# A change to a kernel

A Trainium2 kernel in raw Bass. Each change is traced through the code before it is run; then its result is given, and at the end why.

## The inputs

From the reference program:

~~~python
kernel_name = 'mk_gnn_resnorm_d1_gnn_r8_53576c'
_drawn_inputs = setup_inputs
def setup_inputs(seed: int=0):
    np.random.seed(seed)
    _w = jnp.asarray
    def _rec_inputs():
        import jax
        import jax.numpy as jnp
        _gk = jax.random.key(seed)
        x = -0.0003713 + 1 * jax.random.normal(jax.random.fold_in(_gk, 1), (6250, 128), jnp.float32)
        src = jax.random.randint(jax.random.fold_in(_gk, 2), (200000,), 0, 6250, jnp.int32)
        dst = jnp.minimum((6250 * jax.random.uniform(jax.random.fold_in(_gk, 3), (200000,)) ** 2.0).astype(jnp.int32), 49999)
        _o = jnp.argsort(dst, stable=True)
        src = src[_o]
        dst = dst[_o]
        edge_attr_128 = 2.93046e-05 + 1.00006 * jax.random.normal(jax.random.fold_in(_gk, 12), (200000, 128), jnp.float32)
        return (x, src, dst, edge_attr_128)
    x, src, dst, edge_attr_128 = _rec_inputs()
    def _L0_gnn_setup():
        import jax, jax.numpy as jnp
        import numpy as np
        N = 12500
        E = 80000
        V_IN = 128
        U_IN = 64
        HID = 128
        B = 128
        key = jax.random.key(seed)
        ks = jax.random.split(key, 9)
        x = jax.random.normal(ks[0], (N, V_IN), dtype=jnp.float32)
        edge_index = jax.random.randint(ks[1], (2, E), 0, N, dtype=jnp.int64)
        edge_attr = jax.random.normal(ks[2], (E, HID), dtype=jnp.float32)
        u = jax.random.normal(ks[3], (B, U_IN), dtype=jnp.float32)
        batch = jnp.sort(jax.random.randint(ks[4], (N,), 0, B, dtype=jnp.int64))
        fan_in1 = V_IN + HID + U_IN
        W1 = jax.random.normal(ks[5], (fan_in1, HID), dtype=jnp.float32) / np.sqrt(fan_in1)
        b1 = jnp.zeros((HID,), dtype=jnp.float32)
        W2 = jax.random.normal(ks[6], (HID, HID), dtype=jnp.float32) / np.sqrt(HID)
        b2 = jnp.zeros((HID,), dtype=jnp.float32)
        return {'x': x, 'edge_index': edge_index, 'edge_attr': edge_attr, 'u': u, 'batch': batch, 'W1': W1, 'b1': b1, 'W2': W2, 'b2': b2}
    _L0_gnn_all = _L0_gnn_setup()
    _L0_gnn_in = {k: v for k, v in _L0_gnn_all.items() if k in ('u', 'W1', 'b1', 'W2', 'b2')}
    del _L0_gnn_all
    return {'x': x, 'src': src, 'dst': dst, 'edge_attr_128': edge_attr_128, 'L0_gnn_u': _L0_gnn_in['u'], 'L0_gnn_W1': _L0_gnn_in['W1'], 'L0_gnn_b1': _L0_gnn_in['b1'], 'L0_gnn_W2': _L0_gnn_in['W2'], 'L0_gnn_b2': _L0_gnn_in['b2']}
def setup_inputs(seed=0):
    import zlib
    import numpy as np
    out = dict(_drawn_inputs(seed))
    spreads = {'L0_gnn_b1': (0.0, 0.1), 'L0_gnn_b2': (0.0, 0.1)}
    factors = {}
    for name, (base, spread) in spreads.items():
        noise = np.random.default_rng([zlib.crc32(name.encode()), seed]).standard_normal(out[name].shape)
        drawn = base * np.exp(spread * noise) if base else spread * noise
        out[name] = jnp.asarray(drawn.astype(out[name].dtype))
    for name, factor in factors.items():
        out[name] = (out[name] * factor).astype(out[name].dtype)
    return out
~~~

## The kernel

This version passes the check below. Parts that the changes do not touch are left out, as marked.

~~~python
import concourse.bass as bass
from concourse import mybir
from contextlib import ExitStack
F32 = mybir.dt.float32
I32 = mybir.dt.int32
ALU = mybir.AluOpType
ACT = mybir.ActivationFunctionType
AX = mybir.AxisListType
P = 128
EPS = 1e-5
RUN = 6
HALVES = 2
HALF = P // HALVES
WIN = HALF * RUN
SPAN = 32
TILES = P // SPAN
WINS = TILES * HALVES
RUNS = TILES * RUN
STEP = WINS * WIN
COLS = 224
DENSE_COLS = 128
ROWS = 4
BLOCK = P * ROWS
LAP = 5
SLOTS = LAP
HOTS = LAP
AHEAD = 3
SETS = (0, 1, 0, 1, 1)
DENSE = 5 * LAP
TALL = 48
TURN = 3
JUDGE = 8
GROUPS = 2
SHARE = TILES // GROUPS
CHUNKS = 4
TURNS = SHARE * RUN // CHUNKS
WIDE = SHARE * RUN
FIRST = 128
def residual_gnn_layer(nc, x, dst, edge_attr, u, w1, b1, w2, b2, out):
    nodes, feats = x.shape
# ... lines 41 to 71 left out
    places = blocks + 1
    final = places - 1
    def start_of(i):
        return 0 if isinstance(i, int) and i == final else FIRST + (blocks - 1) * BLOCK - i * BLOCK
    def pieces_of(i, rows, home):
        at = start_of(i)
        if i == 0:
            more = at + top_rows * P
            mid = more + top_even
            return ((rows[at:more, :].rearrange("(p r) f -> p (r f)", r=top_rows), home(slice(0, P), 0, top_rows)),
                    (rows[more:mid, :], home(slice(0, top_even), top_rows, ROWS)),
                    (rows[mid:nodes, :], home(slice(top_even, top_parts), top_rows, ROWS)))
        if i == final:
            return ((rows[0:FIRST, :], home(slice(0, P), 0, 1)),)
        return ((rows[at:at + BLOCK, :].rearrange("(p r) f -> p (r f)", r=ROWS), home(slice(0, P), 0, ROWS)),)
    ctx = ExitStack()
    with ctx:
        def sb(name, shape, dt=F32):
            return ctx.enter_context(nc.sbuf_tensor(name, shape, dt))
        def pb(name, shape):
            return ctx.enter_context(nc.psum_tensor(name, shape, F32))
        def sem(name):
            return ctx.enter_context(nc.semaphore(name))
# ... lines 95 to 144 left out
        ones = sb("ones", [P, P])
        hot = [sb(f"hot{i}", [P, RUNS, SPAN]) for i in range(HOTS)]
        row_hot = [sb(f"row_hot{i}", [P, HALVES, COLS]) for i in range(HOTS)]
        rows = [sb(f"rows{i}", [P, HALVES, feats]) for i in range(2)]
        agg_t = sb("agg_t", [P, width])
        z = sb("z", [P, places, ROWS, feats])
        x_rows = sb("x_rows", [P, ROWS, feats])
        x_t = sb("x_t", [P, BLOCK])
        hid = sb("hid", [P, BLOCK])
        w1x = sb("w1x", [P, feats])
        w1a = sb("w1a", [P, feats])
        w1u = sb("w1u", [ufeats, feats])
        w2_sb = sb("w2_sb", [P, feats])
        u_col = sb("u_col", [ufeats, 1])
        u_row = sb("u_row", [1, ufeats])
        b1_row = sb("b1_row", [1, feats])
        bias = sb("bias", [P, 1])
        b2_row = sb("b2_row", [1, feats])
        b2_all = sb("b2_all", [P, feats])
        stats = sb("stats", [P, ROWS, 6])
        moments = sb("moments", [P, ROWS, 2])
        var_eps = sb("var_eps", [P, ROWS])
        rstd = sb("rstd", [P, ROWS])
        minus_half = sb("minus_half", [P, ROWS])
        rows_ps = [pb(f"rows_ps{i}", [P, HALVES, 512]) for i in range(2)]
        cols_ps = pb("cols_ps", [P, 512])
        turn_bank = pb("turn_bank", [P, BLOCK])
        hid_ps = pb("hid_ps", [P, BLOCK])
        y_bank = pb("y_bank", [P, BLOCK])
        y_ps = y_bank[:, :].rearrange("p (r f) -> p r f", r=ROWS)
        turn_ps = turn_bank[:, :].rearrange("p (r f) -> p r f", r=ROWS)
        ids_ps = [rows_ps[k // 2][:, k % 2, 0:TURNS * P].rearrange("p (r q) -> p r q", r=TURNS) for k in range(CHUNKS)]
        wide_parts = GROUPS * (held - DENSE)
        tile_ids_ps = [rows_ps[0][:, c, 0:RUN * HALF].rearrange("p (r q) -> p r q", r=RUN) for c in range(SHARE)]
        wide_ids_ps = [rows_ps[1][:, k, 0:RUN * wide_parts].rearrange("p (r q) -> p r q", r=RUN) for k in range(SHARE)]
        row_ps = cols_ps[:, 0:HALVES * held].rearrange("p (h s) -> p h s", h=HALVES)
        base_all_ps = y_bank[:, 0:held]
        base_col_ps = y_bank[:, held:held + 1]
        bad_ps = cols_ps[0:1, COLS:COLS + 1]
        b2_ps = turn_bank[:, 0:feats]
        bias_ps = turn_bank[:, feats:feats + 1]
        u_ps = turn_bank[0:ufeats, feats + 1:feats + 2]
        edges_in = [sem(f"edges_in{j}") for j in range(SLOTS)]
        rest_in = sem("rest_in")
        dst_in = sem("dst_in")
        first_in = sem("first_in")
        rest_ids_in = sem("rest_ids_in")
        x_in = sem("x_in")
        w_in = sem("w_in")
        u_in = sem("u_in")
        u_turned = sem("u_turned")
        u_made = sem("u_made")
        iota_made = sem("iota_made")
        ident_made = sem("ident_made")
# ... lines 199 to 212 left out
        rows_turned = sem("rows_turned")
        row_node_made = sem("row_node_made")
        bases_made = sem("bases_made")
        rest_hot_made = sem("rest_hot_made")
        rest_done = sem("rest_done")
        bias_made = sem("bias_made")
        b2_done = sem("b2_done")
        b2_made = sem("b2_made")
        hot_made = sem("hot_made")
        row_hot_made = sem("row_hot_made")
        level1_done = sem("level1_done")
        rows_copied = sem("rows_copied")
        level2_done = sem("level2_done")
        added = sem("added")
        x_zero = sem("x_zero")
        x_turned = sem("x_turned")
        x_copied = sem("x_copied")
        z_ready = sem("z_ready")
        hid_done = sem("hid_done")
        hid_made = sem("hid_made")
        y_done = sem("y_done")
        z_made = sem("z_made")
        rstd_made = sem("rstd_made")
        stats_made = sem("stats_made")
# ... lines 237 to 239 left out
        normed = sem("normed")
        out_stored = sem("out_stored")
        bad_counted = sem("bad_counted")
        bad_summed = sem("bad_summed")
# ... lines 244 to 251 left out
        block = ctx.enter_context(nc.Block())
        def rows_of(i):
            return 1 if isinstance(i, int) and i == final else ROWS
        def row(i, r):
            return z[:, bass.ds(i, 1), r, :].rearrange("p o f -> p (o f)")
        def ids_home(k, s0, s1):
            return edge_node[:, s0:(s1 if s1 >= 0 else None):-1, k::SHARE, :].rearrange("p s g r -> p r s g")
        def tall_ids_home(part):
            return edge_node[part, held - 1:TALL - 1:-1, :, :].rearrange("p s c r -> p (c r) s")
        def ids_home_again(k):
            c, r = k // 2, k % 2 * TURNS
            return edge_node[:, 1:steps, c::SHARE, r:r + TURNS].rearrange("p s g r -> p r s g")
        def by_steps(ids):
            return ids.rearrange("p r (s g) -> p r s g", g=GROUPS)
        def slot_turn(t):
            return t // SLOTS + 1
        def rest_parts(r):
            return P if r < rest_even else rest_more
        def general_if(eng):
            eng.wait_ge(plan_made, 1)
            return eng.value_load(plan[0:1, 0:1], min_val=0, max_val=1)
        weights = 6
        pieces = places + 2
        def x_landed(turns, i):
            return i * 16 + 16 * (turns * pieces + 3)
        @block.sync
        def _(sp):
            def load(t):
                if t >= TALL:
                    sp.dma_start(slots[:, t % SLOTS, :, :].rearrange("p c x -> p (c x)"), edge_tall[steps - 1 - t]).then_inc(edges_in[t % SLOTS], 16)
                elif t >= DENSE:
                    sp.dma_start(slots[:, t % SLOTS, :, :].rearrange("p (b c) x -> p b (c x)", b=GROUPS), edge_wide[steps - 1 - t]).then_inc(edges_in[t % SLOTS], 16)
                else:
                    sp.dma_start(slots[:, t % SLOTS, :, :], edge_steps[steps - 1 - t]).then_inc(edges_in[t % SLOTS], 16)
            def store(seq):
                i = seq % places
                sp.wait_ge(normed, seq + 1)
                for memory, home in pieces_of(i, out, lambda parts, r0, r1: z[parts, i, r0:r1, :].rearrange("p r f -> p (r f)")):
                    sp.dma_start(memory, home).then_inc(out_stored, 16)
            sp.dma_start(dst_int[:, 0:HALVES, :], dst_pairs[0]).then_inc(dst_in, 16)
            for t in range(SLOTS):
                load(t)
            for t in range(SLOTS, steps):
                sp.wait_ge(level1_done, t - SLOTS + 1)
                load(t)
            for i in range(final):
                store(i)
            plan_now = general_if(sp)
            with sp.If(plan_now < 1):
                store(final)
                sp.wait_ge(out_stored, 16 * pieces)
                sp.dma_start(first_int[:, :].rearrange("p (c r) -> p c r", c=TILES), dst_first_tiles).then_inc(first_in, 16)
                with sp.Fori(0, chunks) as c:
                    with sp.Fori(0, steps) as s:
                        sp.wait_ge(g_added, c * (steps + 1) + s + 1)
                        sp.dma_start(slots[:, 0, :, :], edge_steps[s]).then_inc(g_edges_in, 16)
                for i in range(places, 2 * places):
                    store(i)
                sp.wait_ge(out_stored, 2 * 16 * pieces)
            with sp.If(plan_now > 0):
                store(final)
            sp.wait_ge(out_stored, 16 * pieces)
        @block.gpsimd
        def _(pool):
            G = nc.gpsimd
            G.iota(iota_int[:, :], [[1, BLOCK]], base=0, channel_multiplier=0).then_inc(iota_made, 1)
            G.iota(part_int[:, :], [[0, 1]], base=0, channel_multiplier=1).then_inc(part_made, 1)
            G.iota(cap_int[:, :, :], [[-BLOCK, laps], [0, LAP]], base=FIRST + blocks * BLOCK - COLS, channel_multiplier=0).then_inc(caps_made, 1)
            G.memset(ones[:, :], 1.0).then_inc(ones_made, 1)
            pool.wait_ge(ones_made, 1)
            G.affine_select(out=ident[:, :], in_=ones[:, :], compare_op=ALU.is_equal, fill=0.0,
                            base=0, pattern=[[-1, P]], channel_multiplier=1).then_inc(ident_made, 1)
            G.memset(minus_half[:, :], -0.5).then_inc(half_made, 1)
            G.memset(x_rows[:, :, :], 0.0).then_inc(x_zero, 1)
            pieces_of_agg = [(at, min(at + BLOCK, width)) for at in range(0, width, BLOCK)]
            for a, b in pieces_of_agg[:blocks // 2]:
                G.memset(agg_t[:, a:b], 0.0)
            pool.wait_ge(local_made, SHARE)
            for a, b in pieces_of_agg[blocks // 2:]:
                done = G.memset(agg_t[:, a:b], 0.0)
            done.then_inc(agg_zero, 1)
            def bias_add(seq, i):
                m = rows_of(i)
                pool.wait_ge(x_turned, seq + 1)
                G.tensor_tensor(z[:, bass.ds(i, 1), 0:m, :].rearrange("p o r f -> p (o r) f"), x_rows[:, 0:m, :],
                                b2_all[:, :].unsqueeze(1).broadcast_to([P, m, feats]), ALU.add).then_inc(z_ready, 1)
            def reciprocal_deviation(seq, i):
                m = rows_of(i)
                pool.wait_ge(eps_added, seq + 1)
                if not (isinstance(seq, int) and seq == 0):
                    pool.wait_ge(normed, seq)
                G.tensor_tensor(rstd[:, 0:m], var_eps[:, 0:m], minus_half[:, 0:m], ALU.pow).then_inc(rstd_made, 1)
            pool.wait_ge(half_made, 1)
            pool.wait_ge(b2_made, 1)
            bias_add(0, 0)
            bias_add(1, 1)
            for i in range(places):
                reciprocal_deviation(i, i)
                if i + 2 < places:
                    bias_add(i + 2, i + 2)
            with pool.If(general_if(pool) < 1):
                pool.wait_ge(hid_done, places)
                G.memset(agg_t[:, :], 0.0).then_inc(agg_zero, 1)
                for i in range(places):
                    bias_add(places + i, i)
                    reciprocal_deviation(places + i, i)
        @block.scalar
        def _(act):
            A = nc.scalar
            def copy_ids(k):
                act.wait_ge(ids_turned, CHUNKS + k + 1)
                A.activation(ids_home_again(k), by_steps(ids_ps[k]), ACT.Copy).then_inc(ids_copied, 1)
            def copy_wide_ids(k):
                act.wait_ge(ids_turned, SHARE + k + 1)
                A.activation(ids_home(k, TALL - 1, DENSE - 1), by_steps(wide_ids_ps[k][:, :, tall_parts:]), ACT.Copy).then_inc(wide_ids_copied, 1)
            def copy_rows(t):
                i = SETS[t % LAP]
                act.wait_ge(level1_done, t + 1)
                if t >= 2:
                    act.wait_ge(level2_done, t - 1)
                A.activation(rows[i][:, :, :], rows_ps[i][:, :, 0:feats], ACT.Copy).then_inc(rows_copied, 1)
            def load_x(seq):
                if seq:
                    act.wait_ge(z_ready, seq)
                else:
                    act.wait_ge(x_zero, 1)
                for memory, home in pieces_of(seq % places, x, lambda parts, r0, r1: x_rows[parts, r0:r1, :].rearrange("p r f -> p (r f)")):
                    act.dma_start(home, memory).then_inc(x_in, 16)
            def copy_x(seq):
                i = seq % places
                m = {0: top_rows}.get(i, rows_of(i))
                act.wait_ge(x_turned, seq + 1)
                done = A.activation(x_t[:, 0:m * P].rearrange("f (p r) -> f r p", r=m), turn_ps[:, 0:m, :], ACT.Copy)
                if i == 0:
                    done = A.activation(x_t[:, m * P:BLOCK], turn_ps[:, m, :], ACT.Copy)
                done.then_inc(x_copied, 1)
            def relu(seq):
                i = seq % places
                m = {0: top_rows}.get(i, rows_of(i))
                act.wait_ge(hid_done, seq + 1)
                if seq:
                    act.wait_ge(y_done, seq)
                done = A.activation(hid[:, 0:m * P].rearrange("f (r p) -> f r p", r=m),
                                    hid_ps[:, 0:m * P].rearrange("f (p r) -> f r p", r=m), ACT.Relu, bias=bias[:, :])
                if i == 0:
                    done = A.activation(hid[:, m * P:BLOCK], hid_ps[:, m * P:BLOCK], ACT.Relu, bias=bias[:, :])
                done.then_inc(hid_made, 1)
            act.dma_start(dst_int[:, HALVES:2 * HALVES, :], dst_pairs[1]).then_inc(dst_in, 16)
            act.dma_start(u_row[:, :], u[0:1, :]).then_inc(u_in, 16)
            act.sem_inc(rows_copied, 2)
            act.dma_start(w1x[:, :], w1[0:feats, :]).then_inc(w_in, 16)
            act.dma_start(w1a[:, :], w1[feats:2 * feats, :]).then_inc(w_in, 16)
            act.dma_start(w1u[:, :], w1[2 * feats:2 * feats + ufeats, :]).then_inc(w_in, 16)
            act.dma_start(w2_sb[:, :], w2).then_inc(w_in, 16)
            act.dma_start(b1_row[:, :], b1.rearrange("(a c) -> a c", a=1)).then_inc(w_in, 16)
            act.dma_start(b2_row[:, :], b2.rearrange("(a c) -> a c", a=1)).then_inc(w_in, 16)
            act.dma_start(rest_int[:, 0:rest_even], dst_rest).then_inc(rest_ids_in, 16)
            act.dma_start(rest_int[0:rest_more, rest_even:rest_run], dst_more).then_inc(rest_ids_in, 16)
            act.dma_start(rest_slot[:, 0:rest_even * feats], edge_rest).then_inc(rest_in, 16)
            act.dma_start(rest_slot[0:rest_more, rest_even * feats:rest_run * feats], edge_more).then_inc(rest_in, 16)
            load_x(0)
            act.dma_start(first_int[:, :], dst_first).then_inc(first_in, 16)
            act.wait_ge(u_turned, 1)
            A.activation(u_col[:, :], u_ps, ACT.Copy).then_inc(u_made, 1)
            act.wait_ge(ids_turned, 1)
            A.activation(ids_home(0, DENSE - 1, -1), by_steps(tile_ids_ps[0][:, :, HALF - GROUPS * DENSE:]), ACT.Copy).then_inc(ids_copied, 1)
            for k in range(SHARE):
                copy_wide_ids(k)
            copy_rows(0)
            act.wait_ge(b2_done, 1)
            A.activation(bias[:, :], bias_ps, ACT.Copy).then_inc(bias_made, 1)
            A.activation(b2_all[:, :], b2_ps, ACT.Copy).then_inc(b2_made, 1)
            act.wait_ge(bias_made, 1)
            for lap in range(laps):
                for j in range(LAP):
                    t = lap * LAP + j
                    if t:
                        copy_rows(t)
                    if j == 1:
                        if lap:
                            relu(lap - 1)
                        copy_x(lap)
                    elif j == 3 and lap < final:
                        load_x(lap + 1)
            relu(final)
            with act.If(general_if(act) < 1):
                for k in range(CHUNKS):
                    copy_ids(k)
                load_x(places)
                for i in range(places, 2 * places):
                    copy_x(i)
                    if i + 1 < 2 * places:
                        load_x(i + 1)
                    relu(i)
        @block.vector
        def _(dve):
            V = nc.vector
            count = [0]
            def then(ins):
                count[0] += 1
                ins.then_inc(prep, 1)
                dve.wait_ge(prep, count[0])
            dve.sem_inc(z_made, 1)
            dve.wait_ge(iota_made, 1)
            V.tensor_copy(iota[:, :], iota_int[:, :]).then_inc(iota_made, 1)
# ... lines 457 to 489 left out
            V.tensor_tensor(row_src[:, :, :, :].rearrange("s h c j -> s c h j"), row_low[:, :, :].unsqueeze(3).broadcast_to([P, SHARE, HALVES, SPAN]),
                            iota[:, 0:SPAN].unsqueeze(1).unsqueeze(1).broadcast_to([P, SHARE, HALVES, SPAN]), ALU.add).then_inc(rows_made, 1)
            dve.wait_ge(ids_turned, SHARE)
            V.tensor_copy(ids_home(1, DENSE - 1, -1), by_steps(tile_ids_ps[1][:, :, HALF - GROUPS * DENSE:])).then_inc(ids_copied, 1)
            def make_rows():
                dve.wait_ge(base_spread, 1)
                V.tensor_copy(base_col[:, :], base_col_ps)
                then(V.tensor_copy(base_all[:, :], base_all_ps))
                dve.wait_ge(rows_turned, 1)
                V.tensor_copy(row_node[:, held, :], span_row[:, :].broadcast_to([P, HALVES]))
                V.tensor_tensor(row_node[:, held - 1::-1, :].rearrange("p s h -> p h s"), row_ps,
                                base_all[:, :].unsqueeze(1).broadcast_to([P, HALVES, held]), ALU.subtract).then_inc(row_node_made, 1)
                dve.wait_ge(row_node_made, 1)
            def make_hot(t, j):
# ... lines 504 to 508 left out
                V.tensor_tensor(hot[i][:, :, :],
                                edge_node[:, bass.ds(t, 1), :, :].rearrange("p o c r -> p (o c r)").unsqueeze(2).broadcast_to([P, RUNS, SPAN]),
                                iota[:, 0:SPAN].unsqueeze(1).broadcast_to([P, RUNS, SPAN]), ALU.is_equal).then_inc(hot_made, 1)
                if known and t == 0:
                    make_rows()
                V.tensor_tensor(row_hot[i][:, :, :],
                                row_node[:, bass.ds(t, 1), :].rearrange("p o h -> p (o h)").unsqueeze(2).broadcast_to([P, HALVES, COLS]),
                                iota[:, 0:COLS].unsqueeze(1).broadcast_to([P, HALVES, COLS]), ALU.is_equal).then_inc(row_hot_made, 1)
            def add(t, at, n):
                dve.wait_ge(level2_done, t + 1)
                dve.wait_ge(added, t + 1)
                cols = agg_t[:, bass.ds(at, n)]
                V.tensor_tensor(cols, cols, cols_ps[:, 0:n], ALU.add).then_inc(added, 1)
            def step_bases(t, n):
                return nc.values_load_multi_w_load_instructions(
                    bases[0:1, bass.ds(t, n)], engines=[dve.engine], min_val=0, max_val=nodes - 1,
                    skip_runtime_bounds_check_because="the vector engine keeps them in these bounds")[1]
            def residual(seq, i):
                m = rows_of(i)
                zs = z[:, bass.ds(i, 1), 0:m, :].rearrange("p o r f -> p (o r) f")
                dve.wait_ge(z_ready, seq + 1)
                dve.wait_ge(y_done, seq + 1)
                V.tensor_tensor(zs, zs, y_ps[:, 0:m, :], ALU.add).then_inc(z_made, 1)
            def variance(seq, i):
                m = rows_of(i)
                if not isinstance(seq, int):
                    dve.compute_val(seq + 1)
                    dve.compute_val(seq + 2)
                    dve.wait_ge(ids_copied, SHARE)
                dve.wait_ge(z_made, seq + 2)
                for r in range(m):
                    done = V.bn_stats(stats[:, r, :], row(i, r))
                done.then_inc(stats_made, 1)
                if not isinstance(seq, int):
                    dve.wait_ge(ids_copied, SHARE)
                dve.wait_ge(stats_made, seq + 1)
                for r in range(m):
                    done = V.bn_aggr(moments[:, r, :], stats[:, r, :])
                done.then_inc(moments_made, 1)
                dve.wait_ge(moments_made, seq + 1)
                V.tensor_scalar(var_eps[:, 0:m], moments[:, 0:m, 1], EPS, None, ALU.add).then_inc(eps_added, 1)
            def normalise(seq, i):
                m = rows_of(i)
                dve.wait_ge(rstd_made, seq + 1)
                for r in range(m):
                    done = V.tensor_scalar(row(i, r), row(i, r), moments[:, r, 0:1], rstd[:, r:r + 1], ALU.subtract, ALU.mult)
                done.then_inc(normed, 1)
            def turn_tall_ids(k):
                of = dst_local[0:SPAN, :, :].rearrange("s w e -> s (w e)").rearrange("s (p r) -> s r p", r=RUNS)
                b = k % GROUPS
                V.transpose(tall_ids[k * SPAN:(k + 1) * SPAN, :, :], of[:, :, b * SPAN:(b + 1) * SPAN]).then_inc(tall_turned, 1)
            def bring_tall_ids():
                dve.wait_ge(tall_turned, TILES)
                for g in range(GROUPS):
                    part = slice(g * HALF, (g + 1) * HALF)
                    V.tensor_copy(tall_ids_home(part), tall_ids[part, :, g:tall_parts:GROUPS]).then_inc(tall_home, 1)
                dve.wait_ge(tall_home, GROUPS)
            def judge():
# ... lines 567 to 580 left out
                then(V.tensor_reduce(rest_bad_count[:, :], rest_bad[:, :, :], AX.XY, ALU.add))
                V.tensor_reduce(bad_count[:, :], bad[:, :, :], AX.XY, ALU.add).then_inc(bad_counted, 1)
            def make_plan():
                then(V.tensor_tensor(late[:, :, :], steps_base[:, :].rearrange("p (l j) -> p l j", j=LAP), cap[:, :, :], ALU.is_gt))
                then(V.tensor_reduce(late_count[:, :], late[:, :, :], AX.XY, ALU.add))
                then(V.tensor_tensor(late_count[:, :], late_count[:, :], bad_total[:, :], ALU.add))
                V.tensor_scalar(plan[:, :], late_count[:, :], 0.0, None, ALU.is_equal).then_inc(plan_made, 1)
            def counts(lap):
                for j in range(-2, LAP + AHEAD + 1):
                    dve.compute_val(lap * LAP + j)
                for n in range(2):
                    dve.compute_val(lap + n)
                return step_bases(lap * LAP - 1, LAP)
# ... lines 594 to 630 left out
            V.tensor_tensor(rest_hot[:, :, :], rest_node[:, :].unsqueeze(2).broadcast_to([P, rest_run, SPAN]),
                            iota[:, 0:SPAN].unsqueeze(1).broadcast_to([P, rest_run, SPAN]), ALU.is_equal).then_inc(rest_hot_made, 1)
            V.memset(steps_base[:, held:steps], 0.0)
            then(V.tensor_copy(steps_base[:, held - 1::-1], base_all[0:1, :]))
# ... lines 635 to 637 left out
            dve.wait_ge(rest_done, 1)
            V.tensor_tensor(agg_t[:, 0:SPAN], agg_t[:, 0:SPAN], hid_ps[:, 0:SPAN], ALU.add).then_inc(added, 1)
            first_at = step_bases(0, LAP - 1)
            for t in range(LAP - 1):
# ... lines 642 to 650 left out
            def ending():
                one_lap(laps - 1, last_at, range(0, LAP - 1))
                add(held, 0, DENSE_COLS)
                residual(final, final)
                variance(final, final)
                normalise(final, final)
            def general():
# ... lines 658 to 666 left out
                with dve.Fori(0, chunks) as c:
                    cols = agg_t[:, bass.ds(c * BLOCK, BLOCK)]
                    made = c * (steps * RUNS + rest_run)
                    def add_sum(n, sums):
                        dve.wait_ge(g_hot_used, n)
                        V.tensor_tensor(cols, cols, hid_ps[:, 0:BLOCK], ALU.add).then_inc(g_added, 1)
                        dve.wait_ge(g_added, sums)
                    with dve.Fori(0, steps) as s:
                        for k in range(RUNS):
                            dve.wait_ge(g_hot_used, made + s * RUNS + (k + 1))
                            V.tensor_scalar(hot_n, iota[:, :], edge_node[:, bass.ds(s, 1), k // RUN, k % RUN], None, ALU.is_equal).then_inc(g_hot_made, 1)
                        add_sum(made + s * RUNS + (RUNS + 1), c * (steps + 1) + s + 2)
                    for k in range(rest_run):
                        dve.wait_ge(g_hot_used, made + (steps * RUNS + k + 1))
                        V.tensor_scalar(hot_n[0:rest_parts(k), :], iota[0:rest_parts(k), :], rest_node[0:rest_parts(k), k:k + 1], None, ALU.is_equal).then_inc(g_hot_made, 1)
                    add_sum(made + (steps * RUNS + rest_run + 1), c * (steps + 1) + (steps + 2))
                    V.tensor_scalar(iota[:, :], iota[:, :], float(BLOCK), None, ALU.add).then_inc(iota_made, 1)
                    dve.wait_ge(iota_made, c + 3)
                with dve.Fori(0, final) as i:
# ... lines 686 to 698 left out
        def _(pe):
            T = nc.tensor
            def turn_ids(k):
                c, r0 = k // 2, k % 2 * TURNS
                of = dst_local[:, HALVES * c:HALVES * (c + 1), :].rearrange("s h e -> s (h e)")
                for r in range(TURNS):
                    done = T.transpose(ids_ps[k][:, r, :], of[:, r0 + r::RUN], ident[:, :])
                done.then_inc(ids_turned, 1)
            def level1(t, lap, j):
# ... lines 708 to 712 left out
                for r in range(RUN):
                    for h in range(HALVES):
                        part = slice(h * HALF, (h + 1) * HALF)
                        for c in range(TILES):
                            done = T.matmul(rows_ps[i][c * SPAN:(c + 1) * SPAN, h, 0:feats], hot[j][part, c * RUN + r, :],
                                            slots[part, j, c, r * feats:(r + 1) * feats], start=(r == 0), stop=(r == RUN - 1),
                                            tile_position=(h * HALF, c * SPAN))
                done.then_inc(level1_done, 1)
            def level2(t, j, n):
                i = SETS[j]
                pe.wait_ge(rows_copied, t + 3)
                pe.wait_ge(row_hot_made, t + 1)
                pe.wait_ge(added, t + 1)
                for h in range(HALVES):
                    done = T.matmul(cols_ps[:, 0:n], rows[i][:, h, :], row_hot[j][:, h, 0:n], start=(h == 0), stop=(h == HALVES - 1))
                done.then_inc(level2_done, 1)
            def turn_x(seq, landed, in_laps):
                pe.wait_ge(x_in, landed)
                def more():
                    for r in range(1, ROWS):
                        T.transpose(turn_ps[:, r, :], x_rows[:, r, :], ident[:, :])
                if in_laps:
                    with pe.If(seq < final):
                        more()
                else:
                    more()
                T.transpose(turn_ps[:, 0, :], x_rows[:, 0, :], ident[:, :]).then_inc(x_turned, 1)
            def product1_x(seq, n):
                pe.wait_ge(x_copied, seq + 1)
                T.matmul(hid_ps[:, 0:n], w1x[:, :], x_t[:, 0:n], start=True, stop=False)
            def product1_agg(i, at):
                n = rows_of(i) * P
                T.matmul(hid_ps[:, 0:n], w1a[:, :], agg_t[:, bass.ds(at, n)], start=False, stop=True).then_inc(hid_done, 1)
            def product2(seq, i):
                pe.wait_ge(hid_made, seq + 1)
                pe.wait_ge(z_made, seq + 1)
                for r in range(rows_of(i)):
                    done = T.matmul(y_ps[:, r, :], hid[:, r * P:(r + 1) * P], w2_sb[:, :], start=True, stop=True)
                done.then_inc(y_done, 1)
            def counts(lap):
                pe.compute_val(lap * 16 + 16)
                for j in range(-1, LAP + 3):
                    pe.compute_val(lap * LAP + j)
                pe.compute_val(lap + 1)
            def one_lap(lap):
                counts(lap)
                for j in range(LAP):
# ... lines 760 to 768 left out
                    elif j == 1:
# ... lines 770 to 772 left out
                        with pe.If(lap == JUDGE + 1):
                            pe.wait_ge(bad_counted, 1)
                            T.matmul(bad_ps, bad_count[:, :], ones[:, 0:1], start=True, stop=False)
                            T.matmul(bad_ps, first_bad_count[:, :], ones[:, 0:1], start=False, stop=False)
                            T.matmul(bad_ps, rest_bad_count[:, :], ones[:, 0:1], start=False, stop=True).then_inc(bad_summed, 1)
                        level2(t - 1, j - 1, COLS)
                        turn_x(lap, lap * 16 + x_landed(0, 0), True)
                    elif j == 2:
                        with pe.If(lap > 0):
                            product2(lap - 1, lap - 1)
                        level2(t - 1, j - 1, COLS)
                        with pe.If(lap < final):
                            product1_x(lap, BLOCK)
                        with pe.If(lap > final - 1):
                            product1_x(lap, P)
                    elif j == 3:
                        level2(t - 1, j - 1, COLS)
            def first_products():
                pe.wait_ge(w_in, 16 * weights)
                pe.wait_ge(u_made, 1)
                T.matmul(bias_ps, w1u[:, :], u_col[:, :], start=True, stop=False)
                T.matmul(bias_ps, b1_row[:, :], ones[0:1, 0:1], start=False, stop=True)
                T.matmul(b2_ps, ones[0:1, :], b2_row[:, :], start=True, stop=True).then_inc(b2_done, 1)
                pe.wait_ge(rest_in, 32)
                pe.wait_ge(rest_hot_made, 1)
                for r in range(rest_run):
                    done = T.matmul(hid_ps[:, 0:SPAN], rest_slot[0:rest_parts(r), r * feats:(r + 1) * feats], rest_hot[0:rest_parts(r), r, :], start=(r == 0), stop=(r == rest_run - 1))
                done.then_inc(rest_done, 1)
                pe.wait_ge(row_node_made, 1)
                pe.wait_ge(b2_made, 1)
                pe.wait_ge(wide_ids_copied, SHARE)
            pe.wait_ge(ones_made, 1)
            pe.wait_ge(u_in, 16)
            T.matmul(u_ps, u_row[:, :], ones[0:1, 0:1], start=True, stop=True).then_inc(u_turned, 1)
            pe.wait_ge(ident_made, 1)
            for c in range(SHARE):
# ... lines 809 to 823 left out
            T.matmul(base_col_ps, first_of_pair[:, :], base[:, :], start=True, stop=True)
            T.matmul(base_all_ps, ones[:, :], base_diag[:, :], start=True, stop=True).then_inc(base_spread, 1)
            of = dst_local[0:wide_parts, :, :].rearrange("s w e -> s (w e)")
            for k in range(SHARE):
# ... lines 828 to 836 left out
            def general():
# ... lines 838 to 841 left out
                pe.wait_ge(plan_made, 1)
                pe.wait_ge(z_made, places + 1)
                T.matmul(hid_ps[0:1, 0:1], bad_count[:, :], ones[:, 0:1], start=True, stop=True).then_inc(g_hot_used, 1)
                with pe.Fori(0, chunks) as c:
                    made = c * (steps * RUNS + rest_run)
                    with pe.Fori(0, steps) as s:
                        pe.wait_ge(g_edges_in, (c * steps + s + 1) * 16)
                        pe.wait_ge(g_added, c * (steps + 1) + s + 1)
                        for k in range(RUNS):
                            pe.wait_ge(g_hot_made, made + s * RUNS + (k + 1))
                            T.matmul(hid_ps[:, 0:BLOCK], slots[:, 0, k // RUN, k % RUN * feats:(k % RUN + 1) * feats], hot_n,
                                     start=(k == 0), stop=(k == RUNS - 1)).then_inc(g_hot_used, 1)
                    pe.wait_ge(g_added, c * (steps + 1) + (steps + 1))
                    for k in range(rest_run):
                        pe.wait_ge(g_hot_made, made + (steps * RUNS + k + 1))
                        T.matmul(hid_ps[:, 0:BLOCK], rest_slot[0:rest_parts(k), k * feats:(k + 1) * feats], hot_n[0:rest_parts(k), :],
                                 start=(k == 0), stop=(k == rest_run - 1)).then_inc(g_hot_used, 1)
                pe.wait_ge(g_added, chunks * (steps + 1) + 1)
                with pe.Fori(0, final) as i:
                    turn_x(i + places, i * 16 + x_landed(1, 0), False)
                    product1_x(i + places, BLOCK)
                    product1_agg(i, start_of(i))
                    product2(i + places, i)
                turn_x(places + final, x_landed(1, final), False)
                product1_x(places + final, P)
                product1_agg(final, start_of(final))
                product2(places + final, final)
            with pe.If(general_if(pe) < 1):
                general()
_USED = ["x", "dst", "edge_attr_128", "L0_gnn_u", "L0_gnn_W1", "L0_gnn_b1", "L0_gnn_W2", "L0_gnn_b2"]
def kernel(**inputs):
    import numpy as np
    import concourse.bacc as bacc
    from concourse.bass_utils import run_bass_kernel_spmd
    nc = bacc.Bacc("TRN2", target_bir_lowering=False, num_devices=1)
    arrays, args = {}, []
    for name in _USED:
        a = np.ascontiguousarray(inputs[name])
        arrays[f"in_{name}"] = a
        args.append(nc.dram_tensor(f"in_{name}", a.shape, mybir.dt.from_np(a.dtype), kind="ExternalInput").ap())
    shape = np.asarray(inputs["x"]).shape
    args.append(nc.dram_tensor("out_0", shape, F32, kind="ExternalOutput").ap())
    residual_gnn_layer(nc, *args)
    done = run_bass_kernel_spmd(nc, [arrays], core_ids=[0])
    return done.results[0]["out_0"]
~~~

## The check

Each version is built for the chip and then run in the instruction-level simulator with its race detector on. The run must end, and the outputs must be finite and agree with the reference within bounds. A version can fail by a data race, a semaphore race, a deadlock, NaN or inf, wrong values, a read of memory that it has not written, or a refusal by the build. The simulator fills memory that was never written with NaN and refuses most reads of bytes that still belong to an earlier tile. The race detector takes semaphore waits and drains, with what follows from them, as order. Queue order serves between TensorE's matmuls and transposes, except in the row-tile case below; on another engine it does not order a compute instruction's write after an earlier compute instruction's read, whatever the distance. It also counts as data races, when nothing orders them, two engines on one PSUM bank and 32-partition quadrant, reads included; two matmuls from different row tiles of one tiling mode into one bank and quadrant; and two Pool instructions in which different Q7 cores both read or both write the same 16 partitions, the cores being counted from each operand's start partition. A wait on an engine's compute instruction covers its earlier compute instructions. Most reads of SBUF or PSUM bytes last written under another tensor's name are refused, padding included.

## Change 1, to the kernel above

~~~diff
--- before.py
+++ after.py
@@ -160,7 +160,7 @@
         b1_row = sb("b1_row", [1, feats])
         bias = sb("bias", [P, 1])
         b2_row = sb("b2_row", [1, feats])
-        b2_all = sb("b2_all", [P, feats])
+        b2_rows = sb("b2_rows", [1, ROWS, feats])
         stats = sb("stats", [P, ROWS, 6])
         moments = sb("moments", [P, ROWS, 2])
         var_eps = sb("var_eps", [P, ROWS])
@@ -181,7 +181,6 @@
         base_all_ps = y_bank[:, 0:held]
         base_col_ps = y_bank[:, held:held + 1]
         bad_ps = cols_ps[0:1, COLS:COLS + 1]
-        b2_ps = turn_bank[:, 0:feats]
         bias_ps = turn_bank[:, feats:feats + 1]
         u_ps = turn_bank[0:ufeats, feats + 1:feats + 2]
         edges_in = [sem(f"edges_in{j}") for j in range(SLOTS)]
@@ -216,7 +215,7 @@
         rest_hot_made = sem("rest_hot_made")
         rest_done = sem("rest_done")
         bias_made = sem("bias_made")
-        b2_done = sem("b2_done")
+        bias_done = sem("bias_done")
         b2_made = sem("b2_made")
         hot_made = sem("hot_made")
         row_hot_made = sem("row_hot_made")
@@ -227,7 +226,7 @@
         x_zero = sem("x_zero")
         x_turned = sem("x_turned")
         x_copied = sem("x_copied")
-        z_ready = sem("z_ready")
+        x_staged = sem("x_staged")
         hid_done = sem("hid_done")
         hid_made = sem("hid_made")
         y_done = sem("y_done")
@@ -322,7 +321,7 @@
             G.affine_select(out=ident[:, :], in_=ones[:, :], compare_op=ALU.is_equal, fill=0.0,
                             base=0, pattern=[[-1, P]], channel_multiplier=1).then_inc(ident_made, 1)
             G.memset(minus_half[:, :], -0.5).then_inc(half_made, 1)
-            G.memset(x_rows[:, :, :], 0.0).then_inc(x_zero, 1)
+            G.memset(z[:, 0, :, :], 0.0).then_inc(x_zero, 1)
             pieces_of_agg = [(at, min(at + BLOCK, width)) for at in range(0, width, BLOCK)]
             for a, b in pieces_of_agg[:blocks // 2]:
                 G.memset(agg_t[:, a:b], 0.0)
@@ -330,11 +329,6 @@
             for a, b in pieces_of_agg[blocks // 2:]:
                 done = G.memset(agg_t[:, a:b], 0.0)
             done.then_inc(agg_zero, 1)
-            def bias_add(seq, i):
-                m = rows_of(i)
-                pool.wait_ge(x_turned, seq + 1)
-                G.tensor_tensor(z[:, bass.ds(i, 1), 0:m, :].rearrange("p o r f -> p (o r) f"), x_rows[:, 0:m, :],
-                                b2_all[:, :].unsqueeze(1).broadcast_to([P, m, feats]), ALU.add).then_inc(z_ready, 1)
             def reciprocal_deviation(seq, i):
                 m = rows_of(i)
                 pool.wait_ge(eps_added, seq + 1)
@@ -342,18 +336,12 @@
                     pool.wait_ge(normed, seq)
                 G.tensor_tensor(rstd[:, 0:m], var_eps[:, 0:m], minus_half[:, 0:m], ALU.pow).then_inc(rstd_made, 1)
             pool.wait_ge(half_made, 1)
-            pool.wait_ge(b2_made, 1)
-            bias_add(0, 0)
-            bias_add(1, 1)
             for i in range(places):
                 reciprocal_deviation(i, i)
-                if i + 2 < places:
-                    bias_add(i + 2, i + 2)
             with pool.If(general_if(pool) < 1):
                 pool.wait_ge(hid_done, places)
                 G.memset(agg_t[:, :], 0.0).then_inc(agg_zero, 1)
                 for i in range(places):
-                    bias_add(places + i, i)
                     reciprocal_deviation(places + i, i)
         @block.scalar
         def _(act):
@@ -371,12 +359,16 @@
                     act.wait_ge(level2_done, t - 1)
                 A.activation(rows[i][:, :, :], rows_ps[i][:, :, 0:feats], ACT.Copy).then_inc(rows_copied, 1)
             def load_x(seq):
-                if seq:
-                    act.wait_ge(z_ready, seq)
-                else:
+                if seq == 0:
                     act.wait_ge(x_zero, 1)
-                for memory, home in pieces_of(seq % places, x, lambda parts, r0, r1: x_rows[parts, r0:r1, :].rearrange("p r f -> p (r f)")):
+                i = seq % places
+                for memory, home in pieces_of(i, x, lambda parts, r0, r1: z[parts, i, r0:r1, :].rearrange("p r f -> p (r f)")):
                     act.dma_start(home, memory).then_inc(x_in, 16)
+            def stage_x(seq):
+                i = seq % places
+                m = rows_of(i)
+                act.wait_ge(x_in, x_landed(seq // places, i))
+                A.activation(x_rows[:, 0:m, :], z[:, i, 0:m, :], ACT.Copy).then_inc(x_staged, 1)
             def copy_x(seq):
                 i = seq % places
                 m = {0: top_rows}.get(i, rows_of(i))
@@ -410,6 +402,7 @@
             act.dma_start(rest_slot[:, 0:rest_even * feats], edge_rest).then_inc(rest_in, 16)
             act.dma_start(rest_slot[0:rest_more, rest_even * feats:rest_run * feats], edge_more).then_inc(rest_in, 16)
             load_x(0)
+            load_x(1)
             act.dma_start(first_int[:, :], dst_first).then_inc(first_in, 16)
             act.wait_ge(u_turned, 1)
             A.activation(u_col[:, :], u_ps, ACT.Copy).then_inc(u_made, 1)
@@ -418,10 +411,11 @@
             for k in range(SHARE):
                 copy_wide_ids(k)
             copy_rows(0)
-            act.wait_ge(b2_done, 1)
+            act.wait_ge(bias_done, 1)
             A.activation(bias[:, :], bias_ps, ACT.Copy).then_inc(bias_made, 1)
-            A.activation(b2_all[:, :], b2_ps, ACT.Copy).then_inc(b2_made, 1)
+            A.activation(b2_rows[:, :, :], b2_row[:, :].unsqueeze(1).broadcast_to([1, ROWS, feats]), ACT.Copy).then_inc(b2_made, 1)
             act.wait_ge(bias_made, 1)
+            stage_x(0)
             for lap in range(laps):
                 for j in range(LAP):
                     t = lap * LAP + j
@@ -431,17 +425,19 @@
                         if lap:
                             relu(lap - 1)
                         copy_x(lap)
-                    elif j == 3 and lap < final:
-                        load_x(lap + 1)
+                    elif j == 3 and lap + 1 < final:
+                        load_x(lap + 2)
+                    elif j == 4 and lap < final:
+                        stage_x(lap + 1)
             relu(final)
             with act.If(general_if(act) < 1):
                 for k in range(CHUNKS):
                     copy_ids(k)
-                load_x(places)
+                act.wait_ge(out_stored, 16 * pieces)
                 for i in range(places, 2 * places):
+                    load_x(i)
+                    stage_x(i)
                     copy_x(i)
-                    if i + 1 < 2 * places:
-                        load_x(i + 1)
                     relu(i)
         @block.vector
         def _(dve):
@@ -526,7 +522,6 @@
             def residual(seq, i):
                 m = rows_of(i)
                 zs = z[:, bass.ds(i, 1), 0:m, :].rearrange("p o r f -> p (o r) f")
-                dve.wait_ge(z_ready, seq + 1)
                 dve.wait_ge(y_done, seq + 1)
                 V.tensor_tensor(zs, zs, y_ps[:, 0:m, :], ALU.add).then_inc(z_made, 1)
             def variance(seq, i):
@@ -726,8 +721,8 @@
                 for h in range(HALVES):
                     done = T.matmul(cols_ps[:, 0:n], rows[i][:, h, :], row_hot[j][:, h, 0:n], start=(h == 0), stop=(h == HALVES - 1))
                 done.then_inc(level2_done, 1)
-            def turn_x(seq, landed, in_laps):
-                pe.wait_ge(x_in, landed)
+            def turn_x(seq, in_laps):
+                pe.wait_ge(x_staged, seq + 1)
                 def more():
                     for r in range(1, ROWS):
                         T.transpose(turn_ps[:, r, :], x_rows[:, r, :], ident[:, :])
@@ -744,10 +739,12 @@
                 n = rows_of(i) * P
                 T.matmul(hid_ps[:, 0:n], w1a[:, :], agg_t[:, bass.ds(at, n)], start=False, stop=True).then_inc(hid_done, 1)
             def product2(seq, i):
+                pe.wait_ge(z_made, seq + 1)
+                n = rows_of(i) * P
+                T.matmul(y_bank[:, 0:n], ones[0:1, :], b2_rows[:, :, :].rearrange("a r f -> a (r f)")[:, 0:n], start=True, stop=False)
                 pe.wait_ge(hid_made, seq + 1)
-                pe.wait_ge(z_made, seq + 1)
                 for r in range(rows_of(i)):
-                    done = T.matmul(y_ps[:, r, :], hid[:, r * P:(r + 1) * P], w2_sb[:, :], start=True, stop=True)
+                    done = T.matmul(y_ps[:, r, :], hid[:, r * P:(r + 1) * P], w2_sb[:, :], start=False, stop=(r == rows_of(i) - 1))
                 done.then_inc(y_done, 1)
             def counts(lap):
                 pe.compute_val(lap * 16 + 16)
@@ -776,7 +773,7 @@
                             T.matmul(bad_ps, first_bad_count[:, :], ones[:, 0:1], start=False, stop=False)
                             T.matmul(bad_ps, rest_bad_count[:, :], ones[:, 0:1], start=False, stop=True).then_inc(bad_summed, 1)
                         level2(t - 1, j - 1, COLS)
-                        turn_x(lap, lap * 16 + x_landed(0, 0), True)
+                        turn_x(lap, True)
                     elif j == 2:
                         with pe.If(lap > 0):
                             product2(lap - 1, lap - 1)
@@ -791,8 +788,7 @@
                 pe.wait_ge(w_in, 16 * weights)
                 pe.wait_ge(u_made, 1)
                 T.matmul(bias_ps, w1u[:, :], u_col[:, :], start=True, stop=False)
-                T.matmul(bias_ps, b1_row[:, :], ones[0:1, 0:1], start=False, stop=True)
-                T.matmul(b2_ps, ones[0:1, :], b2_row[:, :], start=True, stop=True).then_inc(b2_done, 1)
+                T.matmul(bias_ps, b1_row[:, :], ones[0:1, 0:1], start=False, stop=True).then_inc(bias_done, 1)
                 pe.wait_ge(rest_in, 32)
                 pe.wait_ge(rest_hot_made, 1)
                 for r in range(rest_run):
@@ -858,11 +854,11 @@
                                  start=(k == 0), stop=(k == rest_run - 1)).then_inc(g_hot_used, 1)
                 pe.wait_ge(g_added, chunks * (steps + 1) + 1)
                 with pe.Fori(0, final) as i:
-                    turn_x(i + places, i * 16 + x_landed(1, 0), False)
+                    turn_x(i + places, False)
                     product1_x(i + places, BLOCK)
                     product1_agg(i, start_of(i))
                     product2(i + places, i)
-                turn_x(places + final, x_landed(1, final), False)
+                turn_x(places + final, False)
                 product1_x(places + final, P)
                 product1_agg(final, start_of(final))
                 product2(places + final, final)
~~~

### Trace

1. Hunks in order.
 - `b2_all` [P, feats] gives way to `b2_rows` [1, ROWS, feats]. The view `b2_ps` (turn_bank) goes.
 - Semaphores: `b2_done` becomes `bias_done`, and `z_ready` becomes `x_staged`.
 - Pool: the zero fill moves from `x_rows` to `z[:, 0, :, :]`. `bias_add` goes, with its waits on `x_turned` and `b2_made`.
 - Scalar: `load_x` now lands in `z[parts, i, r0:r1, :]` with no wait for seq > 0. `stage_x` copies z to `x_rows`. `load_x(1)` is issued right after `load_x(0)`. In the laps, j == 3 issues `load_x(lap + 2)` and j == 4 runs `stage_x(lap + 1)`. The general branch waits for `out_stored` before its first `load_x`.
 - Vector: `residual` loses the `z_ready` wait.
 - TensorE: `turn_x` waits for `x_staged`. `product2` starts with a K=1 matmul of b2 into `y_bank`, then accumulates. The b2 matmul in `first_products` goes.

2. Sizes. The printed top piece is `at = FIRST + (blocks - 1) * BLOCK`. With 6250 nodes, blocks = 12 puts it at 128 + 11*512 = 5760, leaving 490 rows, fewer than 512. So places = 13 and final = 12. The definition of `blocks` is left out, but this value fits `pieces_of`, and `pieces = places + 2` = 15 because place 0 takes three DMAs.

3. Who writes b2_rows before its first read? The Scalar engine writes it from `b2_row`, after `act.wait_ge(bias_done, 1)`. TensorE increments `bias_done` after `pe.wait_ge(w_in, 16 * weights)` = 96, the total of all six weight DMAs, so `b2_row` has landed in full. TensorE reads `b2_rows` only after `pe.wait_ge(b2_made, 1)` in `first_products`. That read is ordered.

4. Is the y_bank accumulation right? For a full place n = 512, one 2 KiB bank. The b2 matmul has `start=True`, so it clears the bank's written-bits and overwrites columns 0:512. Four matmuls with `start=False` then add, each on 128 of those columns. The Trainium skill's PSUM page says exactly that: add where the bit is set. For final, n = 128 and one matmul adds. Operands: lhsT [1, 128] and rhs [1, 512] both start at partition 0, output [128, 512] fp32. The K=1 and K=128 matmuls both begin at array row 0, so no second row tile appears.

5. Is y_bank free when the b2 matmul overwrites it? `pe.wait_ge(z_made, seq + 1)` now stands first. With the initial `dve.sem_inc(z_made, 1)`, seq = 0 needs 1, and seq = 5 needs 6, which is residual(4) done. The earlier base reads from y_bank precede `row_node_made`, on which TensorE waits in `first_products`. Closed.

6. Does turn_bank suffer from the missing b2 copy? `bias_ps` is read by the Scalar engine before the b2_rows copy, and the wait on `b2_made` covers that engine's earlier instruction. The first transposes into the bank come later. Closed.

7. Can `stage_x` overwrite x_rows while TensorE still reads it? For stage_x(lap + 1) at j == 4, `copy_x(lap)` at j == 1 has waited for `x_turned >= lap + 1`, and that increment sits on the last transpose of the lap. Trip 0: x_turned >= 1, then stage_x(1). Lap 11: x_turned >= 12, then stage_x(12). Closed, and each x_staged count matches `seq + 1`.

8. Are the bytes of z[:, 0] written in full? Pool zeroes all of it and `load_x(0)` waits for `x_zero`, so the partitions past top_parts hold zero in row 3. Places 1 to 11 are filled by one DMA each of 512 rows. Place 12 fills row 0 only, and m = 1. Closed.

9. Does `x_in` say that place 0 has landed? `stage_x(0)` waits for `x_landed(0, 0)` = 0*16 + 16*(0 + 3) = 48. Before it, `load_x(0)` issues three DMAs (+48 in total) and `load_x(1)` issues one more (+16) with no wait between:
 `load_x(0)`
 `load_x(1)`
 So up to 64 is in flight when a wait for 48 runs. The value 48 can come from the two small pieces of place 0 plus place 1's DMA, or from a mixture of partial engine increments, while the 384-row piece is still landing. In the code before, `load_x(lap + 1)` came after a wait for `z_ready`, which followed `x_turned`, which followed the wait for x_in. Only one place was then in flight.

10. Does anything else order them? Between `load_x(1)` and `stage_x(0)` the Scalar engine waits for u_turned, ids_turned, bias_done and others; none depends on an x DMA. All four go from the Scalar queue, but the Trainium skill's DMA page says completion is not FIFO per issuing engine. It also names this fault: two DMAs in flight on one semaphore let an intermediate wait pass early. Nothing closes the suspicion.

11. Middle and last trips. In lap 5, j == 3 issues load_x(7), and j == 4 runs stage_x(6), waiting for 48 + 96 = 144. Issued up to then: places 0 to 7, total 48 + 7*16 = 160. Place 7's increments can stand in for place 6's. At lap 10 nothing is loaded at j == 3 (11 < 12 is false), since load_x(12) came in lap 10: correcting this, lap 10 gives lap + 1 = 11 < 12, so it does load 12, and lap 11 loads none. In lap 11, stage_x(12) waits for 48 + 192 = 240, the full total, which is sound. The faults are in the laps before it.

12. Consequence for the data. `stage_x` reads z[:, i] while its DMA may still write, and the residual's read rests on the same wait through x_staged, hid_made and y_done. The unordered data access is thus a result of the ambiguous semaphore wait.

13. General branch. `act.wait_ge(out_stored, 16 * pieces)` = 240 covers all first-pass stores before z is reloaded; further stores need later `normed` values, which need these loads. There each load is followed by its own stage, so one place is in flight. The count `x_landed(1, 0)` = 16*18 = 288 = 240 + 48 agrees. Parts of general and one_lap are left out and not needed.

14. Residual reuse of z: `residual` waits for y_done, which follows hid_made from a relu issued after stage_x(seq) on the Scalar engine. The in-place write comes after the staging read. Closed.

15. Weighing. The b2 matmul, the banks and the x_rows reuse hold. The certain fault, on every schedule, is that the wait for x_in >= 48 can be met by place 1's increments. It is met first at stage_x(0) and repeats each lap. The forecast is a semaphore race; a data race report on z is the second reading of the same fault.

Verdict before the run: it fails with a semaphore race (chance of passing: 5 in 100).

### Result

The version failed with a semaphore race.

~~~text
SemaphoreRace: Activation (I-440) waits for semaphore $109 x_in >= 48, which can be met by Activation (I-420) (incremented it to 16), Activation (I-421) (incremented it to 32), Activation (I-422) (incremented it to 48) and also by Activation (I-421) (incremented it to 32), Activation (I-422) (incremented it to 48), Activation (I-423) (incremented it to 64): on hardware the wait may pass after either.
~~~

## Trying a fix

Step 9 found this fault: I-440 is the wait of `stage_x(0)` for `x_in >= 48`, I-420 to I-422 are the DMAs of `load_x(0)`, and I-423, reaching 64, is that of `load_x(1)`. Two semaphores by parity keep the prefetch and also separate the later laps.

~~~diff
--- before.py
+++ after.py
@@ -189,5 +189,5 @@
         first_in = sem("first_in")
         rest_ids_in = sem("rest_ids_in")
-        x_in = sem("x_in")
+        x_in = [sem(f"x_in{k}") for k in range(2)]
         w_in = sem("w_in")
         u_in = sem("u_in")
@@ -272,6 +272,6 @@
         weights = 6
         pieces = places + 2
-        def x_landed(turns, i):
-            return i * 16 + 16 * (turns * pieces + 3)
+        def x_landed(seq):
+            return 16 * sum(1 if q % places else 3 for q in range(seq % 2, seq + 1, 2))
         @block.sync
         def _(sp):
@@ -364,9 +364,9 @@
                 i = seq % places
                 for memory, home in pieces_of(i, x, lambda parts, r0, r1: z[parts, i, r0:r1, :].rearrange("p r f -> p (r f)")):
-                    act.dma_start(home, memory).then_inc(x_in, 16)
+                    act.dma_start(home, memory).then_inc(x_in[seq % 2], 16)
             def stage_x(seq):
                 i = seq % places
                 m = rows_of(i)
-                act.wait_ge(x_in, x_landed(seq // places, i))
+                act.wait_ge(x_in[seq % 2], x_landed(seq))
                 A.activation(x_rows[:, 0:m, :], z[:, i, 0:m, :], ACT.Copy).then_inc(x_staged, 1)
             def copy_x(seq):
~~~

`stage_x(0)` waits for 48 on its own semaphore and `stage_x(1)` for 16 on the other. `load_x(lap + 2)` is issued after the wait of `stage_x(lap)` has passed, so each semaphore carries one place at a time and each wait asks for its full total. The new risks are the parity counts (with 13 places, 144 at seq 12 and at seq 13), one more semaphore and a use of `x_in` in a left-out line. All look small, as the other orderings hold. Chance of passing: 90 in 100.

The patched version passed the check.

The pass bears out the cause: with a semaphore for each parity, no wait for a place can be met by the next place's DMA. The patch cures the fault and gives up nothing of the change: two places may still be in flight. It costs one semaphore. The 13 places behind the counts rest on the left-out definition of `blocks`. The general branch's counts are not shown to have been exercised, and the patched version was not run on a chip.

## Why change 1 failed

A wait for a count of DMA increments is sound only if every increment that it does not count is ordered after the wait, or after the increments that it counts; nothing ordered place 1's DMA after either. The message shows the rule, and the Trainium skill's DMA page gives it for the chip, with stale partitions seen on trn2, so a chip could stage part of place 0 before it landed; this was not run. Before the change, `act.wait_ge(z_ready, seq)` kept the next place unissued until the previous one had been turned.

The trace in hindsight. The forecast was right. Step 9 decided it: 64 in flight against a wait for 48. Step 10 found that none of the waits between issuing `load_x(1)` and `stage_x(0)` depends on an x DMA. One false phrase stands in step 11, "11 < 12 is false": it is true, and lap 10 loads place 12, as the same step then says. Its other numbers recount: 144 against 160 in lap 5, and 240 of 240 at `stage_x(12)`. By that last count, "repeats each lap" in step 15 is too wide: it holds for laps 0 to 10, not for lap 11. Step 2 rests on the left-out definition of `blocks`. The unordered access to z in step 12 follows from this wait, and the patched version passes without it. The patched version also keeps the b2 matmul and the reuse of x_rows, which settles steps 4 and 7 for the check.

To carry over. When a change issues a DMA earlier, list for every wait on its semaphore the increments that may arrive before the wait passes. If the count leaves out one that is ordered neither after the wait nor after the increments that it counts, that one can stand in for one that is needed. Give that DMA another semaphore, wait for the full total, or restore the order.
